# A change to a kernel

A Trainium2 kernel in Tile for eight cores. Each change is traced through the code before it is run; then its result is given, and at the end why.

## The inputs

From the reference program:

~~~python
kernel_name = 'mk_perceiver_d1_seqx_r2_924c67'
~~~

The reference program's inputs, by name, type and shape, before any split over the cores:

~~~text
x: bfloat16 [16, 128, 512]
ctx_1024: bfloat16 [16, 2048, 512]
L0_xattn_wq: bfloat16 [512, 512]
L0_xattn_bq: bfloat16 [512]
L0_xattn_wk: bfloat16 [512, 512]
L0_xattn_bk: bfloat16 [512]
L0_xattn_wv: bfloat16 [512, 512]
L0_xattn_bv: bfloat16 [512]
L0_xattn_wo: bfloat16 [512, 512]
L0_xattn_bo: bfloat16 [512]
L0_attn_ln1_scale: bfloat16 [512]
L0_attn_ln1_bias: bfloat16 [512]
L0_attn_wq: bfloat16 [512, 16, 32]
L0_attn_wk: bfloat16 [512, 16, 32]
L0_attn_wv: bfloat16 [512, 16, 32]
L0_attn_wo: bfloat16 [16, 32, 512]
L0_attn_ln2_scale: bfloat16 [512]
L0_attn_ln2_bias: bfloat16 [512]
L0_attn_w1: bfloat16 [512, 2048]
L0_attn_b1: bfloat16 [2048]
L0_attn_w2: bfloat16 [2048, 512]
L0_attn_b2: bfloat16 [512]
L0_ffn_w_gate: bfloat16 [1408, 512]
L0_ffn_w_up: bfloat16 [1408, 512]
L0_ffn_w_down: bfloat16 [512, 1408]
~~~

## The kernel

This version passes the check below.

~~~python
import concourse.bass as bass
import concourse.tile as tile
from concourse import mybir
from concourse.libnrt import PhysicalAddress
from concourse.replica_groups import get_dma_mask_from_physical, logical_to_physical_core_id
F32 = mybir.dt.float32
BF = mybir.dt.bfloat16
ALU = mybir.AluOpType
AF = mybir.ActivationFunctionType
AX = mybir.AxisListType
ET = mybir.EngineType
ALLC = ("core_a", "core_b", "hbm")
GROUPS = [list(range(8))]
NB = 2
S = 2048
SCALE = 1.0 / (32.0 ** 0.5)
C6 = (1.0 / 6.0) * (1.0 + 2.0 ** -22)
def input_shard_spec():
    return {
        "x": (ALLC, None, None),
        "ctx_1024": (ALLC, None, None),
        "L0_ffn_w_gate": (ALLC, None),
        "L0_ffn_w_up": (ALLC, None),
        "L0_ffn_w_down": (ALLC, None),
    }
def kernel(tc, ins, outs):
    nc = tc.nc
    out = outs[0]
    V, A, P, T, SY = nc.vector, nc.scalar, nc.gpsimd, nc.tensor, nc.sync
    from contextlib import ExitStack
    with ExitStack() as st:
        sb = st.enter_context(tc.sbuf_pool(name="sb", bufs=1))
        sb2 = st.enter_context(tc.sbuf_pool(name="sb2", bufs=2))
        sbc = st.enter_context(tc.sbuf_pool(name="sbc", bufs=9))
        ps_o = st.enter_context(tc.psum_pool(name="ps_o", bufs=2))
        ps_w = st.enter_context(tc.psum_pool(name="ps_w", bufs=2))
        att = ExitStack()
        ps_s = att.enter_context(tc.psum_pool(name="ps_s", bufs=1))
        sb3 = att.enter_context(tc.sbuf_pool(name="sb3", bufs=2))
        sb4 = att.enter_context(tc.sbuf_pool(name="sb4", bufs=1))
        tp = [None, None]
        ms = st.enter_context(tc.manual_schedule(engines={ET.PE, ET.Activation, ET.DVE, ET.Pool}))
        ident = sb.tile([128, 128], BF, name="ident")
        P.memset(ident[:], 1.0)
        P.affine_select(out=ident[:], in_=ident[:], compare_op=ALU.is_equal, fill=0.0, base=0,
                        pattern=[[-1, 128]], channel_multiplier=1)
        mhalf = sb.tile([128, 2], F32, name="mhalf")
        P.memset(mhalf[:], -0.5)
        nmask = sb.tile([128, 128], BF, name="nmask")
        P.memset(nmask[:], 0.0)
        P.affine_select(out=nmask[:], in_=nmask[:], compare_op=ALU.is_ge, fill=-1e30, base=0,
                        pattern=[[1, 128]], channel_multiplier=-1)
        VVt = [sb4.tile([128, 4, 16, 33], BF, name=f"VV{i}") for i in range(2)]
        for t in VVt:
            P.memset(t[:, :, :, 32:33], 1.0)
        xs = sb.tile([128, NB, 512], BF, name="xs")
        cTs = []
        def load_ctx(n, split=1):
            src = ins["ctx_1024"][n // 4, (n % 4) * 512:(n % 4 + 1) * 512, :]
            t = sbc.tile([128, 4, 512], BF, name="cT") if n < 6 else sb4.tile([128, 4, 512], BF, name=f"cT{n}")
            w = 4 // split
            for i in range(split):
                SY.dma_start_transpose(out=t[:, i * w:(i + 1) * w, :], in_=src[:, i * w * 128:(i + 1) * w * 128])
            cTs.append(t)
        def load_w(key, rr=None, split=1):
            t = sb.tile([128, 4, 512], BF, name=dict(L0_attn_wo="w_L0_xattn_wq").get(key, "w_" + key))
            ap = ins[key]
            flat = ap.rearrange(rr) if rr else ap
            src, w = flat.rearrange("(k p) n -> p k n", p=128), 512 // split
            for i in range(split):
                SY.dma_start(out=t[:, :, i * w:(i + 1) * w], in_=src[:, :, i * w:(i + 1) * w])
            return t
        load_ctx(0, 2)
        xsrc = ins["x"][:, :, :].rearrange("b p h -> p b h")
        A.dma_start(out=xs[:, 0, :], in_=xsrc[:, 0, :])
        rowsA = sb.tile([8, 128], BF, name="rowsA")
        rowsB = sb.tile([36, 128], BF, name="rowsB")
        r0 = 0
        OFF = {}
        for key, nr in [("L0_xattn_bk", 4), ("L0_xattn_bq", 4), ("L0_xattn_bv", 4), ("L0_attn_ln1_scale", 4),
                        ("L0_attn_ln1_bias", 4), ("L0_attn_ln2_scale", 4), ("L0_attn_ln2_bias", 4), ("L0_attn_b1", 16)]:
            OFF[key] = r0
            r0 += nr
        def load_row(eng, key, nr):
            o = OFF[key]
            dst = rowsA[o:o + nr, :] if o < 8 else rowsB[o - 8:o - 8 + nr, :]
            eng.dma_start(out=dst, in_=ins[key][:].rearrange("(g p) -> g p", p=128))
        load_row(A, "L0_xattn_bk", 4)
        load_row(A, "L0_xattn_bq", 4)
        A.dma_start(out=xs[:, 1, :], in_=xsrc[:, 1, :])
        wk = load_w("L0_xattn_wk", split=2)
        wq = load_w("L0_xattn_wq")
        wv = load_w("L0_xattn_wv")
        for n in range(1, 4):
            load_ctx(n)
        for key, nr in [("L0_xattn_bv", 4), ("L0_attn_ln1_scale", 4), ("L0_attn_ln1_bias", 4), ("L0_attn_ln2_scale", 4),
                        ("L0_attn_ln2_bias", 4), ("L0_attn_b1", 16)]:
            load_row(SY, key, nr)
        wsh = sb.tile([128, 4352], BF, name="gat")
        gsh = wsh[0:88, 0:1024].rearrange("p (j h) -> p j h", j=2)
        ush = wsh[0:88, 1024:2048].rearrange("p (j h) -> p j h", j=2)
        dsh = wsh[0:64, 2048:3456]
        SY.dma_start(out=gsh, in_=ins["L0_ffn_w_gate"][:, :].rearrange("(p j) h -> p j h", j=2))
        SY.dma_start(out=ush, in_=ins["L0_ffn_w_up"][:, :].rearrange("(p j) h -> p j h", j=2))
        SY.dma_start(out=dsh, in_=ins["L0_ffn_w_down"][:, :])
        load_ctx(4)
        load_ctx(5)
        wo = load_w("L0_xattn_wo")
        bo_b = sb.tile([128, 512], BF, name="bo_b")
        SY.dma_start(out=bo_b[:], in_=ins["L0_xattn_bo"][:].unsqueeze(0).broadcast_to([128, 512]))
        b2_b = sb.tile([128, 512], BF, name="b2_b")
        SY.dma_start(out=b2_b[:], in_=ins["L0_attn_b2"][:].unsqueeze(0).broadcast_to([128, 512]))
        aq = load_w("L0_attn_wq", "d h m -> d (h m)")
        ak = load_w("L0_attn_wk", "d h m -> d (h m)")
        av = load_w("L0_attn_wv", "d h m -> d (h m)")
        load_ctx(6)
        load_ctx(7)
        ao = load_w("L0_attn_wo", "h m d -> (h m) d")
        w1, w2 = [], []
        for c in range(4):
            t = sbc.tile([128, 4, 512], BF, name="cT")
            SY.dma_start(out=t[:], in_=ins["L0_attn_w1"][:, c * 512:(c + 1) * 512].rearrange("(k p) n -> p k n", p=128))
            w1.append(t)
        for c in range(4):
            t = sbc.tile([128, 4, 512], BF, name="cT")
            SY.dma_start(out=t[:], in_=ins["L0_attn_w2"][c * 512:(c + 1) * 512, :].rearrange("(k p) n -> p k n", p=128))
            w2.append(t)
        cols = sb.tile([128, 44], F32, name="cols")
        def col(key, i):
            o = OFF[key] + i
            return cols[:, o:o + 1]
        def ln_stats(src, tag):
            st6 = sb2.tile([128, 6], F32, name="st6")
            V.bn_stats(st6[:], src)
            mv = sb2.tile([128, 2], F32, name="mv")
            V.bn_aggr(mv[:], st6[:])
            return mv
        def rstd_of(mv, specs, tag):
            n = len(specs)
            ve = sb2.tile([128, n], F32, name="ve")
            for i, (m, a) in enumerate(specs):
                V.tensor_scalar(out=ve[:, i:i + 1], in0=mv[:, 1:2], scalar1=m, scalar2=a, op0=ALU.mult, op1=ALU.add)
            r = sb2.tile([128, n], F32, name="rstd")
            P.tensor_tensor(out=r[:], in0=ve[:], in1=mhalf[:, 0:n], op=ALU.pow)
            return r
        def quant_scale(src, npart, n, b=0):
            nb = n // 16
            s3 = src.rearrange("p (b k) -> p b k", k=16)
            am = sb2.tile([npart, nb], F32, name=f"q_am{b}")
            V.tensor_reduce(out=am[:], in_=s3, axis=AX.X, op=ALU.max, apply_absolute_value=True)
            sc = sb2.tile([npart, nb], F32, name=f"q_sc{b}")
            V.tensor_scalar(out=sc[:], in0=am[:], scalar1=C6, scalar2=1e-12, op0=ALU.mult, op1=ALU.max)
            inv = sb2.tile([npart, nb], F32, name=f"q_inv{b}")
            V.reciprocal(inv[:], sc[:])
            bc = lambda t: t[:].unsqueeze(2).broadcast_to([npart, nb, 16])
            return s3, bc(sc), bc(inv)
        def quant_scales(srcs, npart, n, b):
            nb = n // 16
            s3 = [x.rearrange("p (b k) -> p b k", k=16) for x in srcs]
            mk = lambda nm: [sb2.tile([npart, nb], F32, name=f"{nm}{b}{i}") for i in range(len(srcs))]
            am, sc, inv = mk("q_am"), mk("q_sc"), mk("q_inv")
            for x, a in zip(s3, am):
                V.tensor_reduce(out=a[:], in_=x, axis=AX.X, op=ALU.max, apply_absolute_value=True)
            for a, c in zip(am, sc):
                V.tensor_scalar(out=c[:], in0=a[:], scalar1=C6, scalar2=1e-12, op0=ALU.mult, op1=ALU.max)
            for c, v in zip(sc, inv):
                V.reciprocal(v[:], c[:])
            bc = lambda t: t[:].unsqueeze(2).broadcast_to([npart, nb, 16])
            return [(x, bc(c), bc(v)) for x, c, v in zip(s3, sc, inv)]
        def quant_fin(a, m, sc, dst, E):
            for _ in range(2):
                V.scalar_tensor_tensor(out=a, in0=m, scalar=6291456.0, in1=a, op0=ALU.max, op1=ALU.subtract)
            E.tensor_tensor(out=dst.rearrange("p (b k) -> p b k", k=16), in0=a.rearrange("p (b k) -> p b k", k=16), in1=sc, op=ALU.mult)
        QT, xnTs, xns = [None, None], [None, None], [None, None]
        def q_ln(b):
            mv = ln_stats(xs[:, b, :], "q")
            r = rstd_of(mv, [(1.0, 1e-5)], "q")
            xn = xns[b] = sb2.tile([128, 512], BF, name="xn")
            V.tensor_scalar(out=xn[:], in0=xs[:, b, :], scalar1=mv[:, 0:1], scalar2=r[:, 0:1], op0=ALU.subtract, op1=ALU.mult)
        def q_tr(b):
            p = ps_w.tile([128, 4, 128], BF, name="pw")
            for i in range(4):
                T.transpose(p[:, i, :], xns[b][:, i * 128:(i + 1) * 128], ident[:])
            xnTs[b] = sb2.tile([128, 4, 128], BF, name="xnT")
            V.tensor_copy(xnTs[b][:], p[:])
        def q_mm(b):
            pq = ps_w.tile([128, 4, 128], F32, name="pw")
            for g in range(4):
                for k in range(4):
                    T.matmul(pq[:, g, :], lhsT=wq[:, k, g * 128:(g + 1) * 128], rhs=xnTs[b][:, k, :], start=(k == 0), stop=(k == 3))
            QT[b] = sb.tile([128, 4, 128], BF, name=f"QT{b}")
            V.tensor_tensor(out=QT[b][:], in0=pq[:], in1=cols[:, 4:8].unsqueeze(2).broadcast_to([128, 4, 128]), op=ALU.add)
        KTs, VVs, Os = {}, {}, [None, None]
        def pK(n, g):
            def f():
                if g == 0:
                    KTs[n] = sb3.tile([128, 4, 512], BF, name="KT")
                p = ps_w.tile([128, 512], F32, name="pw")
                for k in range(4):
                    T.matmul(p[:], lhsT=wk[:, k, g * 128:(g + 1) * 128], rhs=cTs[n][:, k, :], start=(k == 0), stop=(k == 3))
                if g == 2 or n == 0 and g == 0:
                    V.tensor_scalar(out=KTs[n][:, g, :], in0=p[:], scalar1=col("L0_xattn_bk", g), scalar2=None, op0=ALU.add)
                else:
                    A.activation(out=KTs[n][:, g, :], in_=p[:], func=AF.Identity, bias=col("L0_xattn_bk", g))
            return f
        def pV(n, j):
            def f():
                VVs[n] = VVt[n % 2]
                p = ps_w.tile([128, 512], F32, name="pw")
                for k in range(4):
                    T.matmul(p[:], lhsT=cTs[n][:, k, j * 128:(j + 1) * 128], rhs=wv[:, k, :], start=(k == 0), stop=(k == 3))
                src = p[:].rearrange("p (h d) -> p h d", d=32)
                V.tensor_copy(VVs[n][:, j, :, 0:32], src)
            return f
        def scores(n, j):
            b = n // 4
            sps = ps_s.tile([128, 4, 512], F32, name="S")
            for g in range(4):
                for r in range(4):
                    T.matmul(sps[:, r, g * 128:(g + 1) * 128], lhsT=KTs[n][32 * r:32 * r + 32, g, j * 128:j * 128 + 128],
                             rhs=QT[b][32 * r:32 * r + 32, g, :], start=True, stop=True)
            pr = sb3.tile([128, 4, 4, 128], BF, name="Pr")
            A.activation(out=pr[:].rearrange("p r g q -> p r (g q)"), in_=sps[:], func=AF.Exp, scale=SCALE)
            return pr
        def pv(n, j, pr):
            b, kt = n // 4, (n % 4) * 4 + j
            if kt == 0:
                Os[b] = [ps_o.tile([128, 512], F32, name="Ob") for _ in range(2)]
            O = Os[b]
            for r in range(4):
                for g in range(4):
                    h = 4 * g + r
                    slot = r * 4 + g
                    o = O[slot // 8][:, (slot % 8) * 33:(slot % 8) * 33 + 33]
                    T.matmul(o, lhsT=pr[:, r, g, :], rhs=VVs[n][:, j, h, :], start=(kt == 0 and slot % 8 == 0), stop=(kt == 15),
                             skip_group_check=True)
        ones_c = sb.tile([128, 1], BF, name="ones_c")
        P.memset(ones_c[:], 1.0)
        def unsafe_flag(rl, bad):
            rc = sb2.tile([128, 16], F32, name="g_rc")
            V.tensor_scalar(out=rc[:], in0=rl[:], scalar1=1e-30, scalar2=1e18, op0=ALU.max, op1=ALU.min)
            V.tensor_tensor(out=bad, in0=rc[:], in1=rl[:], op=ALU.not_equal)
        def flag_value(every, p):
            T.matmul(p[:].rearrange("p (r c) -> p r c", r=8), lhsT=ones_c[:], rhs=every, start=True, stop=True)
            fl = sb.tile([1, 1], mybir.dt.int32, name="g_fl")
            V.tensor_reduce(out=fl[:], in_=p[:], axis=AX.X, op=ALU.max)
            return fl
        def softmax_running_max(b, sbt, wt, ao_):
            O = sbt.tile([128, 512], F32, name="x1")
            ml = sbt.tile([128, 128], F32, name="xb")
            m, l, nb, rs, cr = (ml[:, i * 16:(i + 1) * 16] for i in range(5))
            src = ins["ctx_1024"][b, :, :].rearrange("(p n) h -> p n h", n=16)
            for c in range(4):
                raw = sbt.tile([128, 4, 512], BF, name="u")
                SY.dma_start(out=raw[:], in_=src[:, c * 4:c * 4 + 4, :])
                cT = sbt.tile([128, 4, 512], BF, name="am")
                for k in range(4):
                    p = wt([128, 512], BF)
                    for j in range(4):
                        T.transpose(p[:, j * 128:(j + 1) * 128], raw[:, j, k * 128:(k + 1) * 128], ident[:])
                    V.tensor_copy(cT[:, k, :], p[:])
                for g in range(4):
                    gs = slice(g * 128, (g + 1) * 128)
                    p = wt([128, 512])
                    for k in range(4):
                        T.matmul(p[:], lhsT=wk[:, k, gs], rhs=cT[:, k, :], start=(k == 0), stop=(k == 3))
                    kt = sbt.tile([128, 512], BF, name="z")
                    V.tensor_scalar(out=kt[:], in0=p[:], scalar1=col("L0_xattn_bk", g), scalar2=None, op0=ALU.add)
                    p = wt([128, 4, 128])
                    for j in range(4):
                        for k in range(4):
                            T.matmul(p[:, j, :], lhsT=cT[:, k, j * 128:(j + 1) * 128], rhs=wv[:, k, gs], start=(k == 0), stop=(k == 3))
                    vt = sbt.tile([128, 4, 128], BF, name="aoT")
                    V.tensor_copy(vt[:], p[:])
                    for r in range(4):
                        h = 4 * g + r
                        hs_ = slice(h, h + 1)
                        sp = wt([128, 512])
                        T.matmul(sp[:], lhsT=QT[b][32 * r:32 * r + 32, g, :], rhs=kt[32 * r:32 * r + 32, :], start=True, stop=True)
                        V.tensor_reduce(out=rs[:, hs_], in_=sp[:], axis=AX.X, op=ALU.max)
                        if c > 0:
                            V.tensor_tensor(out=rs[:, hs_], in0=rs[:, hs_], in1=m[:, hs_], op=ALU.max)
                        V.tensor_scalar(out=nb[:, hs_], in0=rs[:, hs_], scalar1=-SCALE, scalar2=None, op0=ALU.mult)
                        if c > 0:
                            A.activation(out=cr[:, hs_], in_=m[:, hs_], func=AF.Exp, scale=SCALE, bias=nb[:, hs_])
                        V.tensor_copy(m[:, hs_], rs[:, hs_])
                        pr = sbt.tile([128, 512], BF, name="fq")
                        A.activation(out=pr[:], in_=sp[:], func=AF.Exp, scale=SCALE, bias=nb[:, hs_])
                        V.tensor_reduce(out=rs[:, hs_], in_=pr[:], axis=AX.X, op=ALU.add)
                        tpp = wt([128, 4, 128], BF)
                        for j in range(4):
                            T.transpose(tpp[:, j, :], pr[:, j * 128:(j + 1) * 128], ident[:])
                        pt = sbt.tile([128, 4, 128], BF, name="fk")
                        V.tensor_copy(pt[:], tpp[:])
                        op = wt([128, 32])
                        for j in range(4):
                            T.matmul(op[:], lhsT=pt[:, j, :], rhs=vt[:, j, r * 32:(r + 1) * 32], start=(j == 0), stop=(j == 3))
                        oh = O[:, h * 32:(h + 1) * 32]
                        if c == 0:
                            V.tensor_copy(oh, op[:])
                            V.tensor_copy(l[:, hs_], rs[:, hs_])
                        else:
                            V.scalar_tensor_tensor(out=oh, in0=oh, scalar=cr[:, hs_], in1=op[:], op0=ALU.mult, op1=ALU.add)
                            V.scalar_tensor_tensor(out=l[:, hs_], in0=l[:, hs_], scalar=cr[:, hs_], in1=rs[:, hs_], op0=ALU.mult, op1=ALU.add)
            V.reciprocal(nb, l)
            V.tensor_tensor(out=ao_[:].rearrange("p (h d) -> p h d", d=32), in0=O[:].rearrange("p (h d) -> p h d", d=32),
                            in1=nb.unsqueeze(2).broadcast_to([128, 16, 32]), op=ALU.mult)
        def heads_out(O, dst):
            d5 = dst.rearrange("p (g r d) -> p r g d", g=4, r=4)
            rl = sb2.tile([128, 16], F32, name="rl")
            for bk in range(2):
                o4 = O[bk][:, 0:264].rearrange("p (s d) -> p s d", d=33)
                V.reciprocal(rl[:, bk * 8:bk * 8 + 8], o4[:, :, 32])
                for rr in range(2):
                    V.tensor_tensor(out=d5[:, bk * 2 + rr], in0=o4[:, rr * 4:rr * 4 + 4, 0:32],
                                    in1=rl[:, bk * 8 + rr * 4:bk * 8 + rr * 4 + 4].unsqueeze(2).broadcast_to([128, 4, 32]), op=ALU.mult)
            return rl
        wmine = sb.tile([128, 2112], BF, name="wmine")
        wall = sb.tile([128, 8, 2112], BF, name="wall")
        def ffn_weights():
            qa = sb4.tile([88, 1024], F32, name="qa_w")
            qm = sb4.tile([88, 1024], F32, name="qm_w")
            jobs = [(wsh[0:88, 0:1024], 88, 1024), (wsh[0:88, 1024:2048], 88, 1024),
                    (wsh[0:64, 2048:2752], 64, 704), (wsh[0:64, 2752:3456], 64, 704)]
            def gu_tr(i, j):
                qd = wsh[0:88, i * 1024:(i + 1) * 1024]
                dst = wmine[:, i * 704:(i + 1) * 704].rearrange("p (k c j) -> p j k c", k=4, j=2)
                p = ps_w.tile([128, 4, 88], BF, name="pw")
                for k in range(4):
                    T.transpose(p[:, k, :], qd[:, j * 512 + k * 128:j * 512 + (k + 1) * 128], ident[0:88, 0:88])
                V.tensor_copy(dst[:, j], p[:])
            for i, (qd, npt, n) in enumerate(jobs):
                yield
                s3, sc, inv = quant_scale(qd, npt, n)
                a, m = qa[0:npt, 0:n], qm[0:npt, 0:n]
                P.tensor_tensor(out=a.rearrange("p (b k) -> p b k", k=16), in0=s3, in1=inv, op=ALU.mult)
                yield
                A.activation(out=m, in_=a, func=AF.Abs, scale=4194304.0)
                if i > 1:
                    gu_tr(i - 2, 0)
                yield
                quant_fin(a, m, sc, qd, P)
                if i > 1:
                    gu_tr(i - 2, 1)
            yield
            yield
            dst = wmine[:, 1408:2112].rearrange("p (i d) -> p i d", d=64)
            p = ps_w.tile([128, 11, 64], BF, name="pw")
            for i in range(11):
                T.transpose(p[:, i, :], dsh[:, i * 128:(i + 1) * 128], ident[0:64, 0:64])
            V.tensor_copy(dst, p[:])
            yield
            with tc.collective(replica_groups=GROUPS, shared_outs=[wall[:]], sems=1) as cc:
                (recv,) = cc.sems
                inc = cc.remote_dma_broadcast_einops(wall[:], wmine[:], remote_sem=recv, repeat="R p f -> S p R f")
                cc.wait_inc(recv, inc, acquire=[wall[:]])
        outA = sb.tile([128, 544], BF, name="outA")
        outB = sb.tile([128, 512], BF, name="outB")
        bads = outA[:, 512:544]
        sbt2 = [None, None]
        ps_t = [None]
        late = [False]
        spill = [False]
        ffnA = {}
        def tail(b, t=None, redo=False):
            t = b if t is None else t
            sbt = tp[t]
            cnt = [0]
            only = [False]
            def wt(sh, dt=F32):
                cnt[0] += 1
                if t == 0:
                    if spill[0]:
                        return ps_t[0].tile(sh, dt, name="pt")
                    return ps_w.tile(sh, dt, name="pw")
                if only[0]:
                    return ps_o.tile(sh, dt, name="Ob")
                if cnt[0] % (4 if late[0] else 3) == 1:
                    return ps_o.tile(sh, dt, name="Ob")
                if late[0] and cnt[0] % 4 == 3:
                    return ps_w.tile(sh, dt, name="pw")
                return ps_t[0].tile(sh, dt, name="pt")
            def warm(n):
                if t == 1:
                    p = wt([128, 512])
                    for _ in range(n):
                        T.matmul(p[:], lhsT=ident[:], rhs=wo[:, 0, :], start=True, stop=True)
            def tr4(src, n=4):
                p = wt([128, n, 128], BF)
                for i in range(n):
                    T.transpose(p[:, i, :], src[:, i * 128:(i + 1) * 128], ident[:])
                return p
            def tr_pair(src):
                if t == 0:
                    p = tr4(src)
                    return p[:, 0:2, :], p[:, 2:4, :]
                return tr4(src[:, 0:256], 2)[:], tr4(src[:, 256:512], 2)[:]
            def affine4(dst, ps, s, o):
                for k in range(4):
                    p = ps[k // 2][:, k % 2, :]
                    if k < 2:
                        V.tensor_scalar(out=dst[:, k, :], in0=p, scalar1=col(s, k), scalar2=col(o, k), op0=ALU.mult, op1=ALU.add)
                    else:
                        A.activation(out=dst[:, k, :], in_=p, func=AF.Identity, scale=col(s, k), bias=col(o, k))
            def halves(dst, ps):
                V.tensor_copy(dst[:, 0:2], ps[0])
                A.copy(dst[:, 2:4], ps[1])
            ao_ = sbt.tile([128, 512], BF, name="ao_")
            if redo:
                softmax_running_max(b, sbt, wt, ao_)
            else:
                rl = heads_out(Os[b], ao_[:])
            va = sbt.tile([128, 16, 33], BF, name="va")
            P.memset(va[:, :, 32:33], 1.0)
            xb = sbt.tile([128, 512], F32, name="xb")
            P.tensor_tensor(out=xb[:], in0=xs[:, b, :], in1=bo_b[:], op=ALU.add)
            yield
            yield
            p = tr4(ao_[:])
            aoT = sbt.tile([128, 4, 128], BF, name="aoT")
            obv = OFF["L0_xattn_bv"]
            V.tensor_tensor(out=aoT[:], in0=p[:], in1=cols[:, obv:obv + 4].unsqueeze(2).broadcast_to([128, 4, 128]), op=ALU.add)
            if not redo:
                unsafe_flag(rl, bads[:, b * 16:b * 16 + 16])
            yield
            pw = wt([128, 512])
            for k in range(4):
                T.matmul(pw[:], lhsT=aoT[:, k, :], rhs=wo[:, k, :], start=(k == 0), stop=(k == 3))
            warm(10)
            x1 = sbt.tile([128, 512], F32, name="x1")
            V.tensor_tensor(out=x1[:], in0=pw[:], in1=xb[:], op=ALU.add)
            mv = ln_stats(x1[:], "l1")
            r = rstd_of(mv, [(1.0, 1e-5), (1.0 + 1e-6, 1e-11)], "l1")
            yield
            z = sbt.tile([128, 512], BF, name="z")
            V.tensor_scalar(out=z[:], in0=x1[:], scalar1=mv[:, 0:1], scalar2=r[:, 1:2], op0=ALU.subtract, op1=ALU.mult)
            y0 = sbt.tile([128, 512], F32, name="y0")
            P.tensor_scalar(out=y0[:], in0=x1[:], scalar1=mv[:, 0:1], scalar2=r[:, 0:1], op0=ALU.subtract, op1=ALU.mult)
            base = sbt.tile([128, 512], F32, name="xb")
            P.tensor_tensor(out=base[:], in0=x1[:], in1=b2_b[:], op=ALU.add)
            yield
            only[0] = True
            p = tr_pair(z[:])
            zT = sbt.tile([128, 4, 128], BF, name="zT")
            affine4(zT, p, "L0_attn_ln1_scale", "L0_attn_ln1_bias")
            def mask_bank():
                bank = ps_t[0].tile([128, 512], F32, name="pt") if t == 1 else wt([128, 512])
                T.matmul(bank[:].rearrange("p (g q) -> p g q", g=4), lhsT=ident[:], rhs=nmask[:].unsqueeze(1).broadcast_to([128, 4, 128]),
                         start=True, stop=False, skip_group_check=True)
                return bank
            banks = [mask_bank() for _ in range(4)] if t == 1 else None
            yield
            qk = []
            for w, nm in ((aq, "fq"), (ak, "fk")):
                pq = wt([128, 4, 128])
                for g in range(4):
                    for k in range(4):
                        T.matmul(pq[:, g, :], lhsT=w[:, k, g * 128:(g + 1) * 128], rhs=zT[:, k, :], start=(k == 0), stop=(k == 3))
                f = sbt.tile([128, 4, 128], BF, name=nm)
                V.tensor_scalar(out=f[:], in0=pq[:], scalar1=0.0, scalar2=0.001, op0=ALU.max, op1=ALU.add)
                qk.append(f)
            yield
            fq, fk = qk
            pv_ = wt([128, 512])
            for k in range(4):
                T.matmul(pv_[:], lhsT=zT[:, k, :], rhs=av[:, k, :], start=(k == 0), stop=(k == 3))
            A.copy(va[:, :, 0:32], pv_[:].rearrange("p (h d) -> p h d", d=32))
            yield
            am = sbt.tile([128, 4, 4, 128], BF, name="am")
            for rr in range(4):
                bank = banks[rr] if t == 1 else mask_bank()
                for g in range(4):
                    T.matmul(bank[:, g * 128:(g + 1) * 128], lhsT=fk[32 * rr:32 * rr + 32, g, :],
                             rhs=fq[32 * rr:32 * rr + 32, g, :], start=False, stop=True, skip_group_check=True)
                dst = am[:, rr].rearrange("p g q -> p (g q)")
                if rr % 2 == 0:
                    V.tensor_scalar(out=dst, in0=bank[:], scalar1=0.0, scalar2=None, op0=ALU.max)
                else:
                    A.activation(out=dst, in_=bank[:], func=AF.Relu)
                if rr % 2:
                    yield
            only[0] = False
            O = [wt([128, 512]) for _ in range(2)]
            for rr in range(4):
                for g in range(4):
                    slot = rr * 4 + g
                    T.matmul(O[slot // 8][:, (slot % 8) * 33:(slot % 8) * 33 + 33], lhsT=am[:, rr, g, :], rhs=va[:, 4 * g + rr, :],
                             start=True, stop=True, skip_group_check=True)
            at = sbt.tile([128, 512], BF, name="ao_")
            heads_out(O, at[:])
            warm(4)
            yield
            p = tr_pair(at[:])
            atT = sbt.tile([128, 4, 128], BF, name="aoT")
            halves(atT, p)
            yield
            pw = wt([128, 512])
            for k in range(4):
                T.matmul(pw[:], lhsT=atT[:, k, :], rhs=ao[:, k, :], start=(k == 0), stop=(k == 3))
            warm(10)
            xa = sbt.tile([128, 512], F32, name="xa")
            V.tensor_tensor(out=xa[:], in0=pw[:], in1=y0[:], op=ALU.add)
            mv = ln_stats(xa[:], "l2")
            r = rstd_of(mv, [(1.0, 1e-6)], "l2")
            P.tensor_tensor(out=base[:], in0=base[:], in1=xa[:], op=ALU.add)
            yield
            y = sbt.tile([128, 512], BF, name="z")
            V.tensor_scalar(out=y[:], in0=xa[:], scalar1=mv[:, 0:1], scalar2=r[:, 0:1], op0=ALU.subtract, op1=ALU.mult)
            yield
            p = tr_pair(y[:])
            yT = sbt.tile([128, 4, 128], BF, name="zT")
            affine4(yT, p, "L0_attn_ln2_scale", "L0_attn_ln2_bias")
            warm(2)
            yield
            u = sbt.tile([128, 16, 128], BF, name="u")
            o1 = OFF["L0_attn_b1"]
            for mq in range(4):
                pm = wt([128, 4, 128])
                for mi in range(4):
                    for k in range(4):
                        T.matmul(pm[:, mi, :], lhsT=w1[mq][:, k, mi * 128:(mi + 1) * 128], rhs=yT[:, k, :], start=(k == 0), stop=(k == 3))
                V.tensor_tensor(out=u[:, mq * 4:mq * 4 + 4, :], in0=pm[:],
                                in1=cols[:, o1 + mq * 4:o1 + mq * 4 + 4].unsqueeze(2).broadcast_to([128, 4, 128]), op=ALU.add)
                if t == 1:
                    A.activation(out=u[:, mq * 4:mq * 4 + 4, :], in_=u[:, mq * 4:mq * 4 + 4, :], func=AF.Gelu_apprx_tanh)
                yield
            if t == 0:
                A.activation(out=u[:], in_=u[:], func=AF.Gelu_apprx_tanh)
                yield
            pw = wt([128, 512])
            for m in range(16):
                T.matmul(pw[:], lhsT=u[:, m, :], rhs=w2[m // 4][:, m % 4, :], start=(m == 0), stop=(m == 15))
                if m == 7:
                    yield
            if t == 0:
                yield
            if t == 1:
                dm = sb2.tile([128, 1], F32, name="dm")
                A.activation(out=dm[:], in_=cols[:, 0:1], func=AF.Silu)
            warm(28)
            x2 = sbt.tile([128, 512], F32, name="x1")
            V.tensor_tensor(out=x2[:], in0=pw[:], in1=base[:], op=ALU.add)
            mv = ln_stats(x2[:], "l3")
            r = rstd_of(mv, [(1.0, 1e-5)], "l3")
            yield
            x3 = sbt.tile([128, 512], F32, name="xb")
            V.tensor_scalar(out=x3[:], in0=x2[:], scalar1=mv[:, 0:1], scalar2=r[:, 0:1], op0=ALU.subtract, op1=ALU.mult)
            xq = sbt.tile([128, 512], BF, name="z")
            qa = sbt.tile([128, 512], F32, name="xa")
            s3, sc, inv = quant_scale(x3[:], 128, 512, t)
            yield
            qa3 = qa[:].rearrange("p (b k) -> p b k", k=16)
            hv = [(0, 512)] if t == 0 else [(0, 256), (256, 512)]
            for lo, hi in hv:
                (P if t == 0 else V).tensor_tensor(out=qa3[:, lo // 16:hi // 16], in0=s3[:, lo // 16:hi // 16], in1=inv[:, lo // 16:hi // 16], op=ALU.mult)
                A.activation(out=x3[:, lo:hi], in_=qa[:, lo:hi], func=AF.Abs, scale=4194304.0)
            yield
            if t == 0:
                P.tensor_scalar(out=x3[:], in0=x3[:], scalar1=6291456.0, scalar2=None, op0=ALU.max)
                P.tensor_tensor(out=qa[:], in0=qa[:], in1=x3[:], op=ALU.add)
                P.tensor_tensor(out=qa[:], in0=qa[:], in1=x3[:], op=ALU.subtract)
            for _ in range(2):
                for lo, hi in hv if t == 1 else ():
                    V.scalar_tensor_tensor(out=qa[:, lo:hi], in0=x3[:, lo:hi], scalar=6291456.0, in1=qa[:, lo:hi], op0=ALU.max, op1=ALU.subtract)
            for lo, hi in hv:
                (P if t == 0 else V).tensor_tensor(out=xq[:, lo:hi].rearrange("p (b k) -> p b k", k=16), in0=qa3[:, lo // 16:hi // 16],
                                in1=sc[:, lo // 16:hi // 16], op=ALU.mult)
            yield
            p = tr_pair(xq[:])
            xqT = sbt.tile([128, 4, 128], BF, name="zT")
            halves(xqT, p)
            yield
            hq = sbt.tile([128, 1408], BF, name="hq")
            hqT = sbt.tile([128, 11, 128], BF, name="hqT")
            hs = {}
            def gu_mm(rp):
                pg, pu = wt([128, 352]), wt([128, 352])
                for p, o in ((pg, 0), (pu, 704)):
                    for k in range(4):
                        T.matmul(p[:].rearrange("p (a c) -> p a c", a=2), lhsT=xqT[:, k, :],
                                 rhs=wall[:, 2 * rp:2 * rp + 2, o + k * 176:o + (k + 1) * 176], start=(k == 0), stop=(k == 3))
                return pg, pu
            def gu_s(rp, pg, pu):
                th = sbt2[t].tile([128, 352], F32, name="th")
                if t == 0:
                    A.activation(out=th[:], in_=pg[:], func=AF.Tanh, scale=0.5)
                else:
                    A.activation(out=th[:], in_=pg[:], func=AF.Silu)
                hs[rp] = (th, pg, pu)
            def gu_a(rp):
                th, pg, pu = hs[rp]
                h = sbt2[t].tile([128, 352], F32, name="h")
                if t == 0:
                    V.scalar_tensor_tensor(out=h[:], in0=th[:], scalar=1.0, in1=pg[:], op0=ALU.add, op1=ALU.mult)
                    V.scalar_tensor_tensor(out=h[:], in0=h[:], scalar=0.5, in1=pu[:], op0=ALU.mult, op1=ALU.mult)
                else:
                    V.tensor_tensor(out=h[:], in0=th[:], in1=pu[:], op=ALU.mult)
                s3, sc, inv = quant_scale(h[:], 128, 352, f"0{rp}")
                a = th[:]
                P.tensor_tensor(out=a.rearrange("p (b k) -> p b k", k=16), in0=s3, in1=inv, op=ALU.mult)
                hs[rp] = (a, h[:], sc)
            def gu_c(rp):
                a, m, sc = hs[rp]
                A.activation(out=m, in_=a, func=AF.Abs, scale=4194304.0)
            def gu_b(rp):
                a, m, sc = hs[rp]
                P.tensor_scalar(out=m, in0=m, scalar1=6291456.0, scalar2=None, op0=ALU.max)
                P.tensor_tensor(out=a, in0=a, in1=m, op=ALU.add)
                P.tensor_tensor(out=a, in0=a, in1=m, op=ALU.subtract)
                P.tensor_tensor(out=hq[:, rp * 352:(rp + 1) * 352].rearrange("p (b k) -> p b k", k=16),
                                in0=a.rearrange("p (b k) -> p b k", k=16), in1=sc, op=ALU.mult)
            def gu_t(rp):
                done, new = rp * 352 // 128, (rp + 1) * 352 // 128
                p = tr4(hq[:, done * 128:new * 128], new - done)
                A.copy(hqT[:, done:new, :], p[:])
            def down(rp, pw):
                for i in range(rp * 352 // 128, (rp + 1) * 352 // 128):
                    T.matmul(pw[:], lhsT=hqT[:, i, :], rhs=wall[:, :, 1408 + i * 64:1408 + (i + 1) * 64], start=(i == 0), stop=(i == 10))
            def fin(pw):
                V.tensor_tensor(out=(outA[:, 0:512] if b == 0 else outB[:]), in0=pw[:], in1=x2[:], op=ALU.add)
            if t == 0:
                ffnA.update(mm=gu_mm, s=gu_s, a=gu_a, c=gu_c, b=gu_b, t=gu_t, down=down, fin=fin, wt=wt)
                yield "ffn"
                return
            for rp in range(4):
                gu_s(rp, *gu_mm(rp))
            def pair_a(rps):
                hh = {}
                for rp in rps:
                    th, pg, pu = hs[rp]
                    hh[rp] = sbt2[t].tile([128, 352], F32, name="h")
                    V.tensor_tensor(out=hh[rp][:], in0=th[:], in1=pu[:], op=ALU.mult)
                qs = quant_scales([hh[rp][:] for rp in rps], 128, 352, t)
                for rp, (s3, sc, inv) in zip(rps, qs):
                    th = hs[rp][0]
                    P.tensor_tensor(out=th[:].rearrange("p (b k) -> p b k", k=16), in0=s3, in1=inv, op=ALU.mult)
                    A.activation(out=hh[rp][:], in_=th[:], func=AF.Abs, scale=4194304.0)
                    hs[rp] = (th[:], hh[rp][:], sc)
            def pair_b(rps, Es):
                for _ in range(2):
                    for rp in rps:
                        a, m, sc = hs[rp]
                        V.scalar_tensor_tensor(out=a, in0=m, scalar=6291456.0, in1=a, op0=ALU.max, op1=ALU.subtract)
                for rp, E in zip(rps, Es):
                    a, m, sc = hs[rp]
                    E.tensor_tensor(out=hq[:, rp * 352:(rp + 1) * 352].rearrange("p (b k) -> p b k", k=16),
                                    in0=a.rearrange("p (b k) -> p b k", k=16), in1=sc, op=ALU.mult)
            yield
            pair_a([0, 1])
            yield
            pair_a([2, 3])
            yield
            pair_b([0, 1], [V, P])
            pair_b([2, 3], [P, V])
            gu_t(0)
            pw = wt([128, 512])
            warm(2)
            gu_t(1)
            down(0, pw)
            warm(2)
            down(1, pw)
            gu_t(3)
            gu_t(2)
            down(2, pw)
            down(3, pw)
            fin(pw)
        gat_ = [None]
        def new_gat():
            gat_[0] = sb.tile([128, 8, 544], BF, name="gat")
        def out_dma(b):
            SY.dma_start(out=out[:, :, :].rearrange("(r b) p h -> b p r h", b=NB)[b], in_=gat_[0][:, :, 0:512])
        def gather_out(b):
            gat = gat_[0]
            src, dst = (outA[:], gat[:]) if b == 0 else (outB[:], gat[:, :, 0:512])
            with tc.collective(replica_groups=GROUPS, shared_outs=[gat[:]], sems=1) as cc:
                (recv,) = cc.sems
                inc = cc.remote_dma_broadcast_einops(dst, src, remote_sem=recv, repeat="R p f -> S p R f")
                cc.wait_inc(recv, inc, acquire=[gat[:]])
            out_dma(b)
        def send_out(b):
            gat = gat_[0]
            with tc.collective(replica_groups=GROUPS, shared_outs=[gat[:]], sems=1, alternate_barrier_sems=True) as cc:
                (recv,) = cc.sems
                for arm in tc.SwitchCoreId([ET.Pool]):
                    rank = arm.logical % 8
                    phys = logical_to_physical_core_id(arm.logical - rank, arm.node_id_4)
                    pa = PhysicalAddress.from_phys(phys, node_id=arm.node_id_4)
                    cc.remote_dma(gat[:, rank, 0:512], outB[:], remote_sem=recv, pid=pa.pnc, routing_id=pa.rid,
                                  dma_engine_mask=get_dma_mask_from_physical(int(arm) % 128, phys))
                    if rank == 0:
                        total = sum(bin(get_dma_mask_from_physical(
                            logical_to_physical_core_id(arm.logical + r, arm.node_id_4), phys)).count("1") for r in range(8))
                        cc.wait_inc(recv, total, acquire=[gat[:]])
            out_dma(b)
        def load_cols(rt, n, o):
            pt = ps_w.tile([128, n], BF, name="pw")
            T.transpose(pt[:], rt[:], ident[0:n, 0:n])
            V.tensor_copy(cols[:, o:o + n], pt[:])
        def warm0(n):
            p = ps_w.tile([128, 128], F32, name="pw")
            for _ in range(n):
                T.matmul(p[:], lhsT=ident[:], rhs=ident[:], start=True, stop=True)
        warm0(32)
        q_ln(0)
        load_cols(rowsA, 8, 0)
        q_tr(0)
        warm0(8)
        for g in range(3):
            pK(0, g)()
        q_mm(0)
        pK(0, 3)()
        q_ln(1)
        fw = ffn_weights()
        tA = None
        plan = {(0, "p"): 2, (1, "k"): 1, (2, "k"): 1, (2, "p"): 1, (3, "k"): 1, (4, "k"): 1, (5, "k"): 1, (5, "p"): 1, (6, "k"): 1,
                (7, "p"): 1, (8, "k"): 1, (9, "k"): 1, (9, "p"): 1, (10, "k"): 1, (11, "k"): 1, (12, "k"): 1, (13, "k"): 1}
        def ta(n, j, pos):
            for _ in range(plan.get((n * 4 + j - 16, pos), 0)):
                next(tA)
        for n in range(7):
            for j in range(4):
                pr = scores(n, j)
                ta(n, j, "s")
                pV(n, j)()
                if n == 6:
                    pV(7, j)()
                pK(n + 1, j)()
                if n < 4:
                    next(fw, None)
                if n == 1 and j == 0:
                    load_cols(rowsB, 36, 8)
                if n == 2 and j == 0:
                    q_tr(1)
                if n == 2 and j == 1:
                    q_mm(1)
                ta(n, j, "k")
                pv(n, j, pr)
                ta(n, j, "p")
            if n == 3:
                for _ in fw:
                    pass
                tp[0] = st.enter_context(tc.sbuf_pool(name="tpA", bufs=1, side="right"))
                sbt2[0] = st.enter_context(tc.sbuf_pool(name="tpA2", bufs=3, side="right"))
                tA = tail(0)
                next(tA)
        F = ffnA
        for j in range(4):
            pr = scores(7, j)
            ta(7, j, "k")
            pv(7, j, pr)
        att.close()
        tp[1] = st.enter_context(tc.sbuf_pool(name="tpB", bufs=1, reuse_waits="tile"))
        sbt2[1] = st.enter_context(tc.sbuf_pool(name="tpB2", bufs=4, reuse_waits="tile"))
        ps_t[0] = st.enter_context(tc.psum_pool(name="ps_t", bufs=4, reuse_waits="tile"))
        tB = tail(1)
        def ffn_mm(rp, sp=False):
            spill[0] = sp
            F["s"](rp, *F["mm"](rp))
            spill[0] = False
        next(tB)
        next(tA)
        next(tB)
        next(tB)
        next(tB)
        next(tA)
        next(tB)
        next(tA)
        next(tB)
        next(tA)
        next(tB)
        next(tB)
        next(tA)
        next(tB)
        next(tB)
        next(tA)
        next(tB)
        next(tA)
        next(tB)
        next(tB)
        next(tA)
        next(tA, None)
        ffn_mm(0)
        next(tB)
        ffn_mm(1, True)
        next(tB)
        next(tB)
        F["a"](0)
        next(tB)
        F["c"](0)
        F["b"](0)
        next(tB)
        F["a"](1)
        next(tB)
        F["c"](1)
        F["b"](1)
        ffn_mm(2)
        next(tB)
        F["a"](2)
        next(tB)
        F["c"](2)
        F["b"](2)
        ffn_mm(3)
        F["a"](3)
        next(tB)
        F["c"](3)
        F["t"](0)
        next(tB)
        F["t"](1)
        F["b"](3)
        next(tB)
        next(tB)
        next(tB)
        F["t"](2)
        next(tB)
        F["t"](3)
        pwA = F["wt"]([128, 512])
        for rp in range(4):
            F["down"](rp, pwA)
        next(tB)
        F["fin"](pwA)
        new_gat()
        gather_out(0)
        late[0] = True
        for _ in tB:
            pass
        fl = flag_value(gat_[0][:, :, 512:544], ps_w.tile([1, 256], F32, name="pw"))
        send_out(1)
        flag = nc.values_load(fl[0:1, 0:1], min_val=0, max_val=128,
                              skip_runtime_bounds_check_because="the value is only compared with zero")
        with tc.If(flag > 0, preferred_fallthrough_block=False):
            for b in range(NB):
                for _ in tail(b, 1, True):
                    pass
                gather_out(b)
~~~

## The check

Each version is built for the chip and then run in the instruction-level simulator with its race detector on. The run must end, and the outputs must be finite and agree with the reference within bounds. A version can fail by a data race, a semaphore race, a deadlock, NaN or inf, wrong values, a read of memory that it has not written, or a refusal by the build. The simulator fills memory that was never written with NaN and refuses most reads of bytes that still belong to an earlier tile. Tile gives a tile its slot at its first write; tiles of one tag take their slots in the order in which the code first writes them, while other ready work may be reordered; a deadlock over slots is found when the kernel is built.

## Change 1, to the kernel above

~~~diff
--- before.py
+++ after.py
@@ -426,7 +426,8 @@
             pw = wt([128, 512])
             for k in range(4):
                 T.matmul(pw[:], lhsT=aoT[:, k, :], rhs=wo[:, k, :], start=(k == 0), stop=(k == 3))
-            warm(10)
+            if redo:
+                warm(10)
             x1 = sbt.tile([128, 512], F32, name="x1")
             V.tensor_tensor(out=x1[:], in0=pw[:], in1=xb[:], op=ALU.add)
             mv = ln_stats(x1[:], "l1")
@@ -497,7 +498,8 @@
             pw = wt([128, 512])
             for k in range(4):
                 T.matmul(pw[:], lhsT=atT[:, k, :], rhs=ao[:, k, :], start=(k == 0), stop=(k == 3))
-            warm(10)
+            if redo:
+                warm(10)
             xa = sbt.tile([128, 512], F32, name="xa")
             V.tensor_tensor(out=xa[:], in0=pw[:], in1=y0[:], op=ALU.add)
             mv = ln_stats(xa[:], "l2")
@@ -537,7 +539,7 @@
             if t == 1:
                 dm = sb2.tile([128, 1], F32, name="dm")
                 A.activation(out=dm[:], in_=cols[:, 0:1], func=AF.Silu)
-            warm(28)
+            warm(8)
             x2 = sbt.tile([128, 512], F32, name="x1")
             V.tensor_tensor(out=x2[:], in0=pw[:], in1=base[:], op=ALU.add)
             mv = ln_stats(x2[:], "l3")
@@ -555,12 +557,8 @@
                 (P if t == 0 else V).tensor_tensor(out=qa3[:, lo // 16:hi // 16], in0=s3[:, lo // 16:hi // 16], in1=inv[:, lo // 16:hi // 16], op=ALU.mult)
                 A.activation(out=x3[:, lo:hi], in_=qa[:, lo:hi], func=AF.Abs, scale=4194304.0)
             yield
-            if t == 0:
-                P.tensor_scalar(out=x3[:], in0=x3[:], scalar1=6291456.0, scalar2=None, op0=ALU.max)
-                P.tensor_tensor(out=qa[:], in0=qa[:], in1=x3[:], op=ALU.add)
-                P.tensor_tensor(out=qa[:], in0=qa[:], in1=x3[:], op=ALU.subtract)
             for _ in range(2):
-                for lo, hi in hv if t == 1 else ():
+                for lo, hi in hv:
                     V.scalar_tensor_tensor(out=qa[:, lo:hi], in0=x3[:, lo:hi], scalar=6291456.0, in1=qa[:, lo:hi], op0=ALU.max, op1=ALU.subtract)
             for lo, hi in hv:
                 (P if t == 0 else V).tensor_tensor(out=xq[:, lo:hi].rearrange("p (b k) -> p b k", k=16), in0=qa3[:, lo // 16:hi // 16],
@@ -602,13 +600,16 @@
             def gu_c(rp):
                 a, m, sc = hs[rp]
                 A.activation(out=m, in_=a, func=AF.Abs, scale=4194304.0)
-            def gu_b(rp):
+            def gu_b(rp, on_pool=False):
                 a, m, sc = hs[rp]
+                dst = hq[:, rp * 352:(rp + 1) * 352]
+                if not on_pool:
+                    quant_fin(a, m, sc, dst, P)
+                    return
                 P.tensor_scalar(out=m, in0=m, scalar1=6291456.0, scalar2=None, op0=ALU.max)
                 P.tensor_tensor(out=a, in0=a, in1=m, op=ALU.add)
                 P.tensor_tensor(out=a, in0=a, in1=m, op=ALU.subtract)
-                P.tensor_tensor(out=hq[:, rp * 352:(rp + 1) * 352].rearrange("p (b k) -> p b k", k=16),
-                                in0=a.rearrange("p (b k) -> p b k", k=16), in1=sc, op=ALU.mult)
+                P.tensor_tensor(out=dst.rearrange("p (b k) -> p b k", k=16), in0=a.rearrange("p (b k) -> p b k", k=16), in1=sc, op=ALU.mult)
             def gu_t(rp):
                 done, new = rp * 352 // 128, (rp + 1) * 352 // 128
                 p = tr4(hq[:, done * 128:new * 128], new - done)
@@ -774,49 +775,49 @@
         next(tB)
         next(tA)
         next(tB)
+        next(tB)
         next(tA)
-        next(tB)
         next(tB)
         next(tA)
         next(tA, None)
         ffn_mm(0)
         next(tB)
-        ffn_mm(1, True)
         next(tB)
         next(tB)
         F["a"](0)
         next(tB)
         F["c"](0)
+        next(tB)
         F["b"](0)
         next(tB)
+        ffn_mm(1)
+        next(tB)
         F["a"](1)
-        next(tB)
         F["c"](1)
-        F["b"](1)
         ffn_mm(2)
-        next(tB)
+        F["b"](1, True)
         F["a"](2)
         next(tB)
         F["c"](2)
-        F["b"](2)
+        F["b"](2, True)
         ffn_mm(3)
+        next(tB)
+        F["t"](0)
+        next(tB)
+        next(tB)
+        next(tB)
+        F["t"](1)
         F["a"](3)
-        next(tB)
         F["c"](3)
-        F["t"](0)
-        next(tB)
-        F["t"](1)
+        next(tB)
+        F["t"](2)
+        next(tB)
         F["b"](3)
-        next(tB)
-        next(tB)
-        next(tB)
-        F["t"](2)
         next(tB)
         F["t"](3)
         pwA = F["wt"]([128, 512])
         for rp in range(4):
             F["down"](rp, pwA)
-        next(tB)
         F["fin"](pwA)
         new_gat()
         gather_out(0)
~~~

### Trace

1. The diff, hunk by hunk.
 - `warm(10)` after the `wo` and `ao` matmuls becomes conditional on `redo`. Two `wt([128, 512])` tiles of `tail(1)` vanish, so `cnt` and the `ps_o`/`ps_t` rotation shift.
 - `warm(28)` becomes `warm(8)`: same tile, fewer matmuls.
 - The `t == 0` rounding of `qa` moves from three Pool instructions to two VectorE `scalar_tensor_tensor` passes over (0, 512).
 - `gu_b` gains `on_pool`; its default path calls `quant_fin`.
 - The driver is reordered: `next(tA)`/`next(tB)`, `ffn_mm`, `a`, `c`, `b`, `t`. `ffn_mm(1, True)` becomes `ffn_mm(1)`, so its `pg`, `pu` come from `ps_w` tag `pw` (2 slots) instead of `ps_t`. `t(0)` and `t(1)` now precede `a(3)`, and one `next(tB)` before `fin` goes.

2. Rounding, `t == 0`. Old form: m = max(x3, 6291456), then (qa + m) - m. New form: qa1 = m - qa, then qa2 = m - qa1. Both round qa at the magnitude of m. `x3` keeps |qa| * 2^22 through both passes, because the max is applied inside the instruction without writing x3. In `quant_fin`, `in0=m`, `in1=a`, out `a`: the same. All operands are SBUF fp32 tiles starting at partition 0, legal on VectorE. `dst` in `gu_b` is `hq[:, rp*352:(rp+1)*352]`, rearranged once in either branch, 352 = 22 * 16. Values hold.

3. Rotation of `tail(1)` without the two warm tiles. `ps_o` when cnt % 3 == 1, else `ps_t` (4 slots), with `only` forcing `ps_o`.
 - cnt 1 `ps_o` (aoT), 2 `pt` (pw), 3 and 4 `ps_o` (z), banks take four `pt`; the pw slot is released by the `x1` add, earlier on VectorE. 5, 6, 7 `ps_o`.
 - O: 8, 9 `pt`; warm(4) 10 `ps_o`; atT 11, 12 `pt`; pw 13 `ps_o`; yT 14, 15 `pt`; warm(2) 16 `ps_o`; pm 17, 18 `pt`, 19 `ps_o`, 20 `pt`; pw 21 `pt`; warm(8) 22 `ps_o`; xqT 23, 24 `pt`.
 - gate/up: 25 o, 26 pt, 27 pt, 28 o, 29 pt, 30 pt, 31 o, 32 pt. Held until `pair_a`: the four `pu` (26, 28, 30, 32) and, through SILU only, the `pg`. 31 waits for 25, released by `silu(0)`; 32 waits for 27, released by `silu(1)`. Both readers are on ScalarE ahead of what needs them. No cycle here.

4. Count of `next(tB)`. Before `ffn_mm(0)` there are 13. Afterwards: 14, 15, 16, a0, 17, c0, 18, b0, 19, mm1, 20, a1, c1, mm2, b1, a2, 21, c2, b2, mm3, 22, t0, 23, 24, 25, t1, a3, c3, 26, t2, 27, b3, 28, t3. `tail(1)` yields: 15 up to `yT`, four for `u` (16 to 19), m == 7 (20), l3 (21), `quant_scale` (22), mult and Abs (23), `xq` (24), `xqT` (25), gate/up matmuls (26), `pair_a` (27, 28). So 28 calls meet 28 yields; no StopIteration.

5. `pw` slots for the A-side FFN. Does each `ffn_mm` find two free slots? `gu_mm(0)` takes both. `gu_a(0)` reads `pg` and then `pu` on VectorE, which frees both; `ffn_mm(1)` follows. `gu_a(1)` frees them before `ffn_mm(2)`, and `gu_a(2)` before `ffn_mm(3)`. So dropping the spill is closed by the later position of `ffn_mm(1)`.

6. What occupies `pw` after `ffn_mm(3)`? `pg, pu = wt([128, 352]), wt([128, 352])` with t = 0 and `spill[0]` False: `return ps_w.tile(sh, dt, name="pw")`. Each tile is 1408 bytes, one bank, and the pool has `bufs=2`. Both slots are full. Their last readers are in `gu_a(3)`: `in1=pg[:]` and `in1=pu[:]`, both on VectorE. The Tanh in `gu_s` reads only `pg` and does not end its life.

7. Next `pw` request: `F["t"](0)`, before `F["a"](3)`. `gu_t` calls `tr4(hq[:, 0:256], 2)`, whose `wt` is the t = 0 one: a third `pw` tile. `ffn_mm` has already reset `spill[0] = False`, and there is no branch to `ps_t`. Its first transpose on TensorE therefore needs a slot whose release is a VectorE instruction of `gu_a(3)`.

8. Can `gu_a(3)` run first? PE, Activation, DVE and Pool are all under `manual_schedule`, so their instruction orders are the order of the code. VectorE instructions between `t(0)` and `a(3)` come from steps 23, 24 and 25.
 - Step 23: VectorE `qa3` product, then ScalarE Abs into `x3`. That Abs stands behind `A.copy(hqT[:, done:new, :], p[:])` of `t(0)`, which waits for the stuck transposes.
 - Step 24: VectorE `scalar_tensor_tensor` with `in0=x3[...]` needs that Abs, so VectorE stops here.
 - Step 25 adds a second loop: `V.tensor_copy(dst[:, 0:2], ps[0])` waits for `tr_pair(xq[:])`, transposes on TensorE after `t(0)`.
 - `a(3)` stands behind all of these on VectorE. The Trainium skill says ScalarE and VectorE queues are strict FIFO, and that TensorE only pulls weight loads ahead while its matmuls stay in program order; a transpose is a matmul there.
 
 The cycle is: `t(0)` transpose waits for slot; slot waits for `gu_a(3)`; `gu_a(3)` waits behind step 24; step 24 waits for Abs; Abs waits behind the `t(0)` copy; that copy waits for the `t(0)` transpose.

9. Could the slot come from elsewhere? The two slots belong to `ps_w` tag `pw`, and `tail(1)` does not use `ps_w` until `late[0]`, set after `gather_out(0)`. Tiles of one tag are first written in code order, so `t(0)`'s tile cannot follow a later one. Before the change the order was `ffn_mm(3)`, `a(3)`, then `t(0)`, so both slots were released first. `t(1)` is also ahead of `a(3)`.

10. Remaining places. hq data: `t(0)` reads columns 0:256 after `b(0)`, `t(1)` 256:640 after `b(1)`, `t(2)` 640:1024 after `b(2)` (ends 1056), `t(3)` 1024:1408 after `b(3)`. `th` with 3 slots: `th(3)` reuses `th(0)`, last read in `b(0)`, earlier in the code. `fin` now follows `down` directly and reads `pwA` complete. No fault there.

11. Weighing: arithmetic, data order and yield counts agree; the one fault is the `pw` slot cycle of steps 6 to 8, which does not depend on timing since every member is fixed in the code's order. The forecast is a deadlock, found over slots when the kernel is built.

Verdict before the run: it deadlocks (chance of passing: 3 in 100).

### Result

The version deadlocked.

~~~text
concourse.bass_interp.DeadlockException: Deadlock detected!
Tile pw_2686 (needed by I-2687, InstMatmult from kernel.py::391) is waiting for a slot of tag 'pw' (without tag= or offset=, a tile's tag is its name) of pool 'ps_w' (bufs=2); all of that tag's slots are held by pw_2664, pw_2665.
If the tiles on a line above must be live at the same time, raise bufs= for their tag or give some of them another tag.
Core 0, ins I-2688, InstMatmult from kernel.py::391 deadlocked waiting for instruction I-2687, InstMatmult from kernel.py::391 to start in instruction I-2688
Core 0, ins I-2689, InstTensorCopy from kernel.py::616 deadlocked waiting for instruction I-2687, InstMatmult from kernel.py::391 to complete in instruction I-2689
Core 0, ins I-2689, InstTensorCopy from kernel.py::616 deadlocked waiting for instruction I-2688, InstMatmult from kernel.py::391 to complete in instruction I-2689
Core 0, ins I-2691, InstActivation from kernel.py::558 deadlocked waiting for instruction I-2689, InstTensorCopy from kernel.py::616 to start in instruction I-2691
Core 0, ins I-2693, InstActivation from kernel.py::558 deadlocked waiting for instruction I-2691, InstActivation from kernel.py::558 to start in instruction I-2693
Core 0, ins I-2694, InstTensorScalarPtr from kernel.py::562 deadlocked waiting for instruction I-2691, InstActivation from kernel.py::558 to complete in instruction I-2694
Core 0, ins I-2695, InstTensorScalarPtr from kernel.py::562 deadlocked waiting for instruction I-2693, InstActivation from kernel.py::558 to complete in instruction I-2695
Core 0, ins I-2695, InstTensorScalarPtr from kernel.py::562 deadlocked waiting for instruction I-2694, InstTensorScalarPtr from kernel.py::562 to start in instruction I-2695
Core 0, ins I-2696, InstTensorScalarPtr from kernel.py::562 deadlocked waiting for instruction I-2694, InstTensorScalarPtr from kernel.py::562 to complete in instruction I-2696
Core 0, ins I-2696, InstTensorScalarPtr from kernels/tile_own_8f
~~~

## Trying a fix

Steps 6 to 8 found it: `pw_2686`, wanted by I-2687, is the tile of `t(0)`; `pw_2664` and `pw_2665` are the third gate/up pair. I-2689, I-2691 and I-2694 are the copy, Abs and rounding. A repair must put `a(3)` before `t(0)`, which also covers `t(1)`.

~~~diff
--- before.py
+++ after.py
@@ -803,4 +803,5 @@
         ffn_mm(3)
         next(tB)
+        F["a"](3)
         F["t"](0)
         next(tB)
@@ -808,5 +809,4 @@
         next(tB)
         F["t"](1)
-        F["a"](3)
         F["c"](3)
         next(tB)
~~~

Both `pw` slots are now released by VectorE reads that wait only for `ffn_mm(3)`. `h(3)` reuses the slot of `h(0)`, last read in `b(0)`, so the earlier `a(3)` needs no more space. Its scales have their own tags, and `c(3)` and `b(3)` still follow in order. The 28 calls of `next(tB)` stay. A second slot cycle behind the first is the remaining risk; the recounted rotation of `tail(1)` shows none. Chance of passing: 92 in 100.

The patched version passed the check.

The pass confirms the slot cycle and the cure, not run on a chip; no hunk was tested alone. The late place of `a(3)` is given up. "third gate/up pair" should be the fourth, rp 3. "must put" is too strong: tiles of another tag for `t(0)` and `t(1)` would also break the loop, untested. "wait only for `ffn_mm(3)`" is false: step 22's VectorE work also stands ahead.

## Why change 1 failed

The deciding rule comes from the code and the check's rules: a tag with `bufs=2` whose two slots are held serves a third tile only after a holder's last use, and on an engine listed in `manual_schedule` that use keeps its place in the engine's code order. In the original kernel `F["a"](3)` stood before `F["t"](0)` and protected it.

On a chip. The build stops while the instructions are being ordered, so no program exists and nothing reaches a chip.

The trace in hindsight. The forecast was right, and steps 6 to 8 decided it. The message shows the chain up to the VectorE instructions; the remaining link to `gu_a(3)` is read from the code. The recounts hold: 28 `next(tB)` calls against 28 yields, 1408 bytes per tile, `hq` columns 0:256, 256:640, 640:1024 and 1024:1408. `t(1)` ahead of `a(3)` was never reached; the patched version has `a(3)` before both. The doubts closed in steps 2, 3 and 5 also got through the check in that version.

To carry over. When calls are reordered on manually scheduled engines, list the holders of each pool tag at every new request, and check that the instruction releasing a slot does not stand, on its own engine, behind work that waits for that request.
